# Redistribution of the last residual sums between the Pool and Vector engines, with filler transposes that keep the Tensor engine clocked up at phase changes

A Trainium2 kernel in raw Bass, reviewed for correctness before it was run.

## The reference

~~~python
import numpy as np
import jax
import jax.numpy as jnp
def _softmax(x, axis=-1):
    return jax.nn.softmax(x, axis=axis)
def _gelu(x):
    return jax.nn.gelu(x, approximate=True)
def _silu(x):
    return jax.nn.silu(x)
def _sigmoid(x):
    return jax.nn.sigmoid(x)
def _layernorm(x, axis=-1, eps=1e-05):
    m = jnp.mean(x, axis=axis, keepdims=True)
    v = jnp.var(x, axis=axis, keepdims=True)
    return (x - m) / jnp.sqrt(v + eps)
def _scatter_add(tgt, idx, src, axis=0):
    return tgt.at[idx].add(src)
def _segment_sum(src, seg, n):
    return jax.ops.segment_sum(src, seg, n)
kernel_name = 'mk_sandwich_d1_jaxref_r2_48c96b'
def setup_inputs(seed: int=0):
    np.random.seed(seed)
    _w = jnp.asarray
    def _L0_attn_setup():
        import jax, jax.numpy as jnp
        import numpy as np
        N = 64
        H = 512
        L = 1024
        BATCH = 8
        def _dplr_kernel(Bc, Cc, Pc, Qc, Lam, step, seq_len):
            z = jnp.exp(-2j * jnp.pi * jnp.arange(seq_len) / seq_len).astype(jnp.complex64)
            g = 2.0 / step * (1.0 - z) / (1.0 + z)
            cden = 1.0 / (g[:, None] - Lam[None, :])
            k00 = jnp.einsum('hn,ln->hl', Cc * Bc, cden)
            k01 = jnp.einsum('hn,ln->hl', Cc * Pc, cden)
            k10 = jnp.einsum('n,ln->l', Qc * Bc, cden)
            k11 = jnp.einsum('n,ln->l', Qc * Pc, cden)
            at_roots = 2.0 / (1.0 + z) * (k00 - k01 * (k10 / (1.0 + k11)))
            return jnp.fft.ifft(at_roots, axis=-1).real
        key = jax.random.key(seed)
        ks = jax.random.split(key, 12)
        s = 1.0 / np.sqrt(N)
        n = jnp.arange(N, dtype=jnp.float32)
        return {'r': jax.random.normal(ks[0], (BATCH, L, H), dtype=jnp.float32), 'B_re': jax.random.normal(ks[1], (N,), dtype=jnp.float32) * s, 'B_im': jax.random.normal(ks[2], (N,), dtype=jnp.float32) * s, 'C_re': jax.random.normal(ks[3], (H, N), dtype=jnp.float32) * s, 'C_im': jax.random.normal(ks[4], (H, N), dtype=jnp.float32) * s, 'P_re': jax.random.normal(ks[5], (N,), dtype=jnp.float32) * s, 'P_im': jax.random.normal(ks[6], (N,), dtype=jnp.float32) * s, 'Q_re': jax.random.normal(ks[7], (N,), dtype=jnp.float32) * s, 'Q_im': jax.random.normal(ks[8], (N,), dtype=jnp.float32) * s, 'diag_re': -0.5 * jnp.ones((N,), dtype=jnp.float32), 'diag_im': jnp.pi * (n - N / 2.0), 'step': jnp.array([0.001], dtype=jnp.float32), 'D': jnp.zeros((1,), dtype=jnp.float32)}
    _L0_attn_in = _L0_attn_setup()
    def _L0_ffn_setup():
        import jax, jax.numpy as jnp
        import numpy as np
        from jax import lax
        T, B, I, M, O = (128, 64, 512, 512, 512)
        def _xavier(key, shape):
            fan_out, fan_in = shape
            limit = float(np.sqrt(6.0 / (fan_in + fan_out)))
            return jax.random.uniform(key, shape, jnp.float32, -limit, limit)
        key = jax.random.key(seed)
        ks = jax.random.split(key, 9)
        x = jax.random.normal(ks[0], (T, B, I), jnp.float32)
        return {'x': x, 'wf': _xavier(ks[1], (M, I)), 'uf': _xavier(ks[2], (M, M)), 'bf': jnp.zeros((M,), jnp.float32), 'wi': _xavier(ks[3], (M, I)), 'ui': _xavier(ks[4], (M, M)), 'bi': jnp.zeros((M,), jnp.float32), 'wc': _xavier(ks[5], (M, I)), 'uc': _xavier(ks[6], (M, M)), 'bc': jnp.zeros((M,), jnp.float32), 'wo': _xavier(ks[7], (O, I)), 'uo': _xavier(ks[8], (O, M)), 'bo': jnp.zeros((O,), jnp.float32), 'in_c': jnp.zeros((M,), jnp.float32)}
    _L0_ffn_in = _L0_ffn_setup()
    _d = {'L0_attn_r': _L0_attn_in['r'], 'L0_attn_B_re': _L0_attn_in['B_re'], 'L0_attn_B_im': _L0_attn_in['B_im'], 'L0_attn_C_re': _L0_attn_in['C_re'], 'L0_attn_C_im': _L0_attn_in['C_im'], 'L0_attn_P_re': _L0_attn_in['P_re'], 'L0_attn_P_im': _L0_attn_in['P_im'], 'L0_attn_Q_re': _L0_attn_in['Q_re'], 'L0_attn_Q_im': _L0_attn_in['Q_im'], 'L0_attn_diag_re': _L0_attn_in['diag_re'], 'L0_attn_diag_im': _L0_attn_in['diag_im'], 'L0_attn_step': _L0_attn_in['step'], 'L0_attn_D': _L0_attn_in['D'], 'L0_ffn_wf': _L0_ffn_in['wf'], 'L0_ffn_uf': _L0_ffn_in['uf'], 'L0_ffn_bf': _L0_ffn_in['bf'], 'L0_ffn_wi': _L0_ffn_in['wi'], 'L0_ffn_ui': _L0_ffn_in['ui'], 'L0_ffn_bi': _L0_ffn_in['bi'], 'L0_ffn_wc': _L0_ffn_in['wc'], 'L0_ffn_uc': _L0_ffn_in['uc'], 'L0_ffn_bc': _L0_ffn_in['bc'], 'L0_ffn_wo': _L0_ffn_in['wo'], 'L0_ffn_uo': _L0_ffn_in['uo'], 'L0_ffn_bo': _L0_ffn_in['bo'], 'L0_ffn_in_c': _L0_ffn_in['in_c']}
    _x0 = _d['L0_attn_r']
    _d['L0_attn_r'] = jax.random.normal(jax.random.fold_in(jax.random.key(seed), 1), (8, 2048, 512), dtype=_x0.dtype)
    del _x0
    return _d
def reference(L0_attn_r, L0_attn_B_re, L0_attn_B_im, L0_attn_C_re, L0_attn_C_im, L0_attn_P_re, L0_attn_P_im, L0_attn_Q_re, L0_attn_Q_im, L0_attn_diag_re, L0_attn_diag_im, L0_attn_step, L0_attn_D, L0_ffn_wf, L0_ffn_uf, L0_ffn_bf, L0_ffn_wi, L0_ffn_ui, L0_ffn_bi, L0_ffn_wc, L0_ffn_uc, L0_ffn_bc, L0_ffn_wo, L0_ffn_uo, L0_ffn_bo, L0_ffn_in_c):
    def _L0_attn_ref(r, B_re, B_im, C_re, C_im, P_re, P_im, Q_re, Q_im, diag_re, diag_im, step, D):
        import jax, jax.numpy as jnp
        import numpy as np
        N = 64
        H = 512
        L = 1024
        BATCH = 8
        def _dplr_kernel(Bc, Cc, Pc, Qc, Lam, step, seq_len):
            z = jnp.exp(-2j * jnp.pi * jnp.arange(seq_len) / seq_len).astype(jnp.complex64)
            g = 2.0 / step * (1.0 - z) / (1.0 + z)
            cden = 1.0 / (g[:, None] - Lam[None, :])
            k00 = jnp.einsum('hn,ln->hl', Cc * Bc, cden)
            k01 = jnp.einsum('hn,ln->hl', Cc * Pc, cden)
            k10 = jnp.einsum('n,ln->l', Qc * Bc, cden)
            k11 = jnp.einsum('n,ln->l', Qc * Pc, cden)
            at_roots = 2.0 / (1.0 + z) * (k00 - k01 * (k10 / (1.0 + k11)))
            return jnp.fft.ifft(at_roots, axis=-1).real
        step_c = jnp.maximum(step[0], 1e-06)
        Bc = B_re + 1j * B_im
        Cc = C_re + 1j * C_im
        Pc = P_re + 1j * P_im
        Qc = Q_re + 1j * Q_im
        Lam = diag_re + 1j * diag_im
        seq_len = r.shape[1]
        K = _dplr_kernel(Bc, Cc, Pc, Qc, Lam, step_c, seq_len)
        nfft = 2 * seq_len
        Kf = jnp.fft.rfft(K, n=nfft, axis=-1)
        uf = jnp.fft.rfft(r, n=nfft, axis=1)
        h1 = jnp.fft.irfft(uf * Kf.T[None], n=nfft, axis=1)[:, :seq_len]
        y1 = h1 + D[0] * r
        return jax.nn.gelu(y1, approximate=False)
    def _L0_ffn_ref(x, wf, uf, bf, wi, ui, bi, wc, uc, bc, wo, uo, bo, in_c):
        import jax, jax.numpy as jnp
        import numpy as np
        from jax import lax
        T, B, I, M, O = (128, 64, 512, 512, 512)
        def _xavier(key, shape):
            fan_out, fan_in = shape
            limit = float(np.sqrt(6.0 / (fan_in + fan_out)))
            return jax.random.uniform(key, shape, jnp.float32, -limit, limit)
        batch = x.shape[1]
        c0 = jnp.broadcast_to(in_c, (batch, in_c.shape[0]))
        def step(c, xt):
            ft = jax.nn.sigmoid(xt @ wf.T + c @ uf.T + bf)
            it = jax.nn.sigmoid(xt @ wi.T + c @ ui.T + bi)
            gt = jnp.tanh(xt @ wc.T + c @ uc.T + bc)
            c = ft * c + it * gt
            return (c, None)
        c_final, _ = lax.scan(step, c0, x)
        h = jnp.tanh(jnp.einsum('tbi,oi->tbo', x, wo) + c_final @ uo.T + bo)
        return h
    x = L0_attn_r
    x = x + _layernorm(_L0_attn_ref(_layernorm(x, axis=-1), L0_attn_B_re, L0_attn_B_im, L0_attn_C_re, L0_attn_C_im, L0_attn_P_re, L0_attn_P_im, L0_attn_Q_re, L0_attn_Q_im, L0_attn_diag_re, L0_attn_diag_im, L0_attn_step, L0_attn_D), axis=-1)
    x = x + _layernorm(_L0_ffn_ref(_layernorm(x, axis=-1), L0_ffn_wf, L0_ffn_uf, L0_ffn_bf, L0_ffn_wi, L0_ffn_ui, L0_ffn_bi, L0_ffn_wc, L0_ffn_uc, L0_ffn_bc, L0_ffn_wo, L0_ffn_uo, L0_ffn_bo, L0_ffn_in_c), axis=-1)
    return x
_drawn_inputs = setup_inputs
def setup_inputs(seed=0):
    import zlib
    import numpy as np
    out = dict(_drawn_inputs(seed))
    spreads = {'L0_attn_diag_re': (-0.5, 0.2),
     'L0_ffn_bf': (0.0, 0.664),
     'L0_ffn_bi': (0.0, 0.591),
     'L0_ffn_bc': (0.0, 0.1),
     'L0_ffn_bo': (0.0, 0.1),
     'L0_ffn_in_c': (0.0, 0.8)}
    factors = {'L0_attn_P_re': 3.212, 'L0_attn_P_im': 3.288, 'L0_attn_Q_re': 3.388, 'L0_attn_Q_im': 3.861}
    for name, (base, spread) in spreads.items():
        noise = np.random.default_rng([zlib.crc32(name.encode()), seed]).standard_normal(out[name].shape)
        drawn = base * np.exp(spread * noise) if base else spread * noise
        out[name] = jnp.asarray(drawn.astype(out[name].dtype))
    for name, factor in factors.items():
        out[name] = (out[name] * factor).astype(out[name].dtype)
    return out
~~~

## The kernel before

This version passed the check below.

Parts that the change does not touch are left out, as marked.

~~~python
import numpy as np
import concourse.bass as bass
from concourse import mybir
from contextlib import ExitStack
F32 = mybir.dt.float32
F16 = mybir.dt.float16
I32 = mybir.dt.int32
ALU = mybir.AluOpType
ACT = mybir.ActivationFunctionType
AX = mybir.AxisListType
MUL, ADD, SUB, MAX = ALU.mult, ALU.add, ALU.subtract, ALU.max
L, B, H, N = 2048, 8, 512, 64
NK = 16
G = 32
NG = H // G
EPS = 1e-5
WORDS = 53204
BACK = 2.0 ** -6
SM_PB = 0
SM_STEP = SM_PB + 8 * 65
SM_D = SM_STEP + 1
SM_BIAS = SM_D + 1
SM_INC = SM_BIAS + 12
SM_BO = SM_INC + 4
SM_COS = SM_BO + 512
SM_SIN = SM_COS + 16
SM_ID = SM_SIN + 16
SM_DM = SM_ID + 128
SM_ONE = SM_DM + 64
SM_MH = SM_ONE + 128
SM_END = SM_MH + 1
KERNEL = {n: i + 1 for i, n in enumerate("ksum inv0 e0t inv1 V Gp kv kdg kdg2".split())}
KERNEL.update({n: i + 1 for i, n in enumerate("id64 dr2 di2 OE0 OE1 V2 Gs".split())})
PARTS = [(0, 0), (0, 1), (1, 0)]
# ... lines 35 to 42 left out
class Chain:
    def __init__(self, engine, sems, name):
        self.engine, self.sems, self.name = engine, sems, name
        self.last, self.count = None, {}
    def __call__(self, name=None):
        if self.last:
            self.engine.wait_ge(self.sems[self.last], self.count[self.last])
        self.last = name or self.name
        self.count[self.last] = self.count.get(self.last, 0) + 1
        return self.engine.e
TODO = {2: "inverse0", 3: "square0", 4: "square1", 5: "square2", 6: "square3", 7: "square4", 8: "square5", 9: "square6", 10: "square7", 11: "parts"}
PIECES_0 = [(-1, 0, G)] + [(k, 0, G) for k in range(5)] + [(5, 0, 16), (5, 16, 32)] + [(6, 8 * i, 8 * i + 8) for i in range(4)]
PIECES = PIECES_0[:6] + [(5, a, b) for a, b in ((0, 12), (12, 24), (24, 32))] + [(6, a, b) for a, b in ((0, 6), (6, 12), (12, 17), (17, 22), (22, 27), (27, 32))]
NP = len(PIECES)
CONVS = [2] * 16
CONV_AT = [range(sum(CONVS[:j]), sum(CONVS[:j + 1])) for j in range(16)]
NORM_FIRST = [0, 4, 1, 5, 6, 7]
EARLY = {10: (0, 1, 2), 11: (3, 4), 12: (5, 6, 7), 13: (8, 9), 14: (10, 11), 15: (12, 13)}
EARLY_ACT = {11: (0, 1, 2, 3, 4), 12: (5, 6, 7), 13: (8, 9), 14: (10, 11), 15: (12, 13)}
def rows_of(k):
    return 6 if k >= 14 else 4 if k < 5 else 5
def norm_place(n):
    return NORM_FIRST.index(n) if n < 8 else n - 2
def pieces(g):
    return PIECES if g else PIECES_0
def piece_base(g):
    return len(PIECES_0) + NP * (g - 1) if g else 0
def piece_done(g, k):
    return piece_base(g) + max(i for i, p in enumerate(pieces(g)) if p[0] == k) + 1
def low_base(m):
    return 7 * min(m, 7) + (min(m, 7) + 1) // 2 + 4 * max(m - 7, 0)
def high_base(m):
    return 2 * low_base(min(m, 7)) + 4 * max(m - 7, 0)
def cut_place(m, f):
    return (0, 7, 1, 2, 3, 4, 5, 6).index(f) if m < 7 and m % 2 == 0 else f
def stored(m):
    return 32 * min(m + 1, 7) + 16 * max(m - 6, 0)
# ... lines 80 to 99 left out
            else:
                places = [("hi", f, n, 6 + f) for f in range(4)] + [("lo", f, n, 7 + f) for f in range(4)]
            if n in (5, 9):
                places += [("start", f, n, 11 + f) for f in range(4)]
        for step, f, i, j in places:
            at[i, j].append((step, n, f))
    for steps in at.values():
        steps.sort(key=lambda x: 2 * cut_place(2 * (x[1] // 4) + x[1] % 2, x[2]) + (x[0] == "lo") if x[0] in ("hi", "lo") else -1)
    return at
WEIGHTS_AT = weight_places()
def win_used(n):
    g, r = divmod(n, 4)
    if r < 2:
        return ("acc", 4 * (g + 1)) if r and g < 3 else ("w_max", 4 * (2 * g + r + 1))
    return "w_lo", low_base(2 * g + r - 1)
NU = 32
GROUPS = 6 * NU
PAIRS = 64
POOL_PAIRS = PAIRS - 3
TOTAL = GROUPS + PAIRS
PROD = {1: (0, 0, 0, 0), 2: (1, 0, 2, 1), 3: (2, 3, 2, 6), 4: (6, 1, 2, 2), 5: (3, 2, 0, 3), 6: (4, 2, 2, 4), 7: (5, 3, 0, 5)}
CHUNKS = (0, 2, 1, 3)
ORDER = [(b, j) for b in range(7) for j in (0, 1)] + [(7, 0), (0, 2), (7, 1), (0, 3)] + [(b, j) for b in range(1, 8) for j in (2, 3)]
def unit(u):
    return ORDER[u]
def unit_at(j, b):
    return ORDER.index((b, j))
def last_unit(u):
    b, j = unit(u)
    return unit_at(j, b - 1) if b else unit_at(j - 2, 7)
JORDER = (2, 3, 0, 1)
BORDER = (7, 0, 1, 2, 3, 4, 5, 6)
LAST_AT = tuple(GROUPS + 16 * i - 2 for i in range(4))
def place(n):
    return n + 2 * sum(n >= a for a in LAST_AT)
def head_unit(U):
    return unit_at(JORDER[U // 8], BORDER[U % 8])
LOADED = [U for U in range(NU) if U % 8 or U >= 16]
PLAIN_UNITS = 2
PLAIN_PAIRS = tuple(m for m in range(PAIRS) if head_unit(m // 2) < PLAIN_UNITS)
PLAIN = tuple(range(6 * PLAIN_UNITS)) + tuple(GROUPS + m for m in PLAIN_PAIRS)
WHOLE = {(0, 0): 0, (1, 0): 1, (1, 1): 2}
# ... lines 142 to 157 left out
STEADY = {
# ... lines 159 to 161 left out
SPECIAL = {
# ... lines 163 to 181 left out
POOL_SUMS = (2, 16, 17, 18, 19)
# ... lines 183 to 193 left out
DVE_AT, ACT_AT = prep_schedule("dve"), prep_schedule("act")
NZ, NRB, NXR = 5, 6, 4
def s4_lstm_program(nc, x, xr, xg, wts, cst, small, four, out):
    ctx = ExitStack()
    with ctx:
        big = ctx.enter_context(nc.sbuf_tensor("big", [128, WORDS], F32))
        bank = [ctx.enter_context(nc.psum_tensor(f"bank{i}", [128, 512], F32)) for i in range(8)]
        kpad = nc.dram_tensor("kpad", (H, 256), F32, kind="Internal")
        yd = nc.dram_tensor("yd", (NG, 128, B, NK, G), F32, kind="Internal").ap()
        wg = nc.dram_tensor("wg", (7, 128, 2, 7, 512), F16, kind="Internal").ap()
        w12d = nc.dram_tensor("w12d", (4, 128, 2, 512), F16, kind="Internal").ap()
        wd = nc.dram_tensor("wd", (128, 2, 4, 512), F16, kind="Internal").ap()
        accd = nc.dram_tensor("accd", (3, 128, 512), F32, kind="Internal").ap()
        xtd = nc.dram_tensor("xtd", (NU - 2, 128, 4, 2, 4, 256), F16, kind="Internal").ap()
        x1d = nc.dram_tensor("x1d", (NU, 2, 128, 2, 512), F32, kind="Internal").ap()
        cfd = nc.dram_tensor("cfd", (2, 128, 4096), F16, kind="Internal").ap()
        names = ("sm cst four kp xt0 xt1 xt2 u00 u01 u02 u03 u10 u11 u12 u13 u20 u21 u22 u23 T0 T1 T2 y0 y1 w wd wu "
                 "pl dv ac pk ak_ it2 den1 den2 dr di E sig1 sig2 sig3 sig4 E0 neg ET CF fac e0 sq sqo as_ ak kw "
                 "KL kd kmax kmx Gm C16 gs kparts w12 C16h "
                 "rows aggr sqs var eps mv "
                 "sub nrm subc nrmc stin st sthi stlo om omhi omlo cv gl "
                 "w_max w_m w_t w_scl w_sum w_hi w_lo acc accs "
                 "wx wc "
                 "yl xl0 xl1 xl2 xl3 xq0 xq1 xq2 xq3 xs0 xs1 yc "
                 "pr ag1 rp r1 yu x1 ag2 r2 x2 ss xh xlo fb "
                 "pb pa p3 p6 p7 k5 ka k6 u1 u2 ga fc ig cn cs chi clo cfd0 cfd1 "
                 "ls wq pre th hag rhm hn hres hfin").split()
        s = {n: ctx.enter_context(nc.semaphore(f"s_{n}")) for n in names}
        for i in range(NXR):
            s[f"xr{i}"] = ctx.enter_context(nc.semaphore(f"s_xr{i}"))
        for i in range(NRB):
            s[f"rb{i}"] = ctx.enter_context(nc.semaphore(f"s_rb{i}"))
# ... lines 226 to 236 left out
        invS = take(4)
        ident = sm[:, SM_ID:SM_ID + 128]
        one = sm[:, SM_ONE:SM_ONE + 128]
        mhalf = sm[:, SM_MH:SM_MH + 1]
# ... lines 241 to 271 left out
        Y = [take(4096).rearrange("p (b k h) -> p b k h", b=8, k=16) for _ in range(2)]
# ... lines 273 to 287 left out
        SUMMED = {3: 1, 4: 2, 5: 4, 6: 3}
# ... lines 289 to 298 left out
        EL = take(2048).rearrange("p (k n) -> p k n", k=16)
        KL = take(2048).rearrange("p (k n) -> p k n", k=16)
        ET = KL
# ... lines 302 to 307 left out
        CF = take(4)
        hc = take(6)
        Er2 = take(256).rearrange("p (a n) -> p a n", a=2)
        EE = [take(256).rearrange("p (a n) -> p a n", a=2) for _ in range(2)]
        LT = take(512).rearrange("p (a n) -> p a n", a=4)
        OE = take(512).rearrange("p (a f s) -> p a f s", a=2, f=2)
        V = take(128)
# ... lines 315 to 321 left out
        PB = sm[:, SM_PB:SM_PB + 520].rearrange("p (r n) -> p r n", r=8)
# ... lines 323 to 341 left out
        FOUR = [(o_, f) for o_ in range(2) for f in range(2)]
        bS, bM, bC = bank[0:2], bank[2:4], bank[4:7]
        NC = len(bC)
# ... lines 345 to 354 left out
        WX, WC = [quarters(a) for a in wx_at], [quarters(a) for a in wc_at]
# ... lines 356 to 434 left out
        def sync_program(e):
# ... lines 436 to 473 left out
            for k in range(16):
# ... lines 475 to 479 left out
                if k in (1, 4, 6, 8, 9):
                    load_u((4, 1, 5, 2, 3)[(1, 4, 6, 8, 9).index(k)])
                if k == 12:
                    load_T(0, 0)
# ... lines 484 to 489 left out
            for i in range(1, NG + 1):
                def weights(j):
                    for step, n, f in WEIGHTS_AT[i, j]:
# ... lines 493 to 498 left out
                        if step == "lo" and f in (3, 6, 7):
                            w.wait_ge(s["w_hi"], high_base(m) + (cut_place(m, f) + 1) * (2 if m < 7 else 1))
                            w.wait_ge(s["w_lo"], low_base(m) + cut_place(m, f) + 1)
                            if f == 7:
                                e.dma_start(w12d[m // 2], wq16[1][:, :, 2]).then_inc(s["w12"], 16)
# ... lines 504 to 550 left out
            def load_x1(v, c):
                b, j = unit(v)
                if 1 <= v <= PLAIN_UNITS:
                    w.wait_ge(s["x2"], 4 * (v - 1) + CHUNKS.index(c) + 1)
                    w.wait_ge(s["xl%d" % c], 32 * v)
                elif v:
# ... lines 557 to 644 left out
            for c in CHUNKS:
                load_x1(1, c)
            w.wait_ge(s["w_lo"], low_base(8))
            w.wait_ge(s["wd"], stored(7))
            w.wait_ge(s["fb"], 12)
# ... lines 650 to 674 left out
            def load_rb(m):
                if m < NRB:
                    w.wait_ge(s["p7"], before(GROUPS - 2 + m // 2))
                else:
                    w.wait_ge(s[f"rb{m % NRB}"], 32 * (m // NRB))
                e.dma_start(rb[m % NRB], x1d[head_unit(m // 2), m % 2]).then_inc(s[f"rb{m % NRB}"], 16)
            def load_last(i):
                j = JORDER[i]
# ... lines 683 to 690 left out
            e.dma_start(Uo, wd).then_inc(s["wu"], 16)
            w.wait_ge(s["chi"], state_parts(NU - 2))
            w.wait_ge(s["clo"], state_parts(NU - 2))
            for l in range(2):
                e.dma_start(Wq[l].rearrange("p q k f -> p q (k f)"), wg[6][:, l]).then_inc(s["wq"], 16)
            load_xu(0)
            load_rb(0)
            load_rb(1)
            load_xu(1)
            load_rb(2)
            load_rb(3)
            load_xu(2)
            load_rb(4)
            load_rb(5)
            w.wait_ge(s["p7"], before(GROUPS))
            e.dma_start(f16(x1_at + 7168, 512), w12d[3].rearrange("p l x -> p (l x)")).then_inc(s["w12"], 16)
            load_xu(3)
            ready = NXR
            for m in range(PAIRS):
                U, p = divmod(m, 2)
                b, j = unit(head_unit(U))
                o = out[b, 512 * j:512 * j + 512, :].rearrange("(r p t) o -> p t r o", r=2, p=2)[p]
                if m < PAIRS - 1:
                    if m < POOL_PAIRS:
                        w.wait_ge(s["hres"], m + 1)
                    else:
                        w.wait_ge(s["hfin"], m - POOL_PAIRS + 1)
                    e.dma_start(o, rb[m % NRB]).then_inc(s[f"rb{m % NRB}"], 16)
                else:
                    for r in range(2):
                        w.wait_ge(s["hfin"], PAIRS - 1 - POOL_PAIRS + r + 1)
                        e.dma_start(o[:, r], rb[m % NRB][:, r]).then_inc(s[f"rb{m % NRB}"], 16)
                if m >= 2 and m + 4 < PAIRS:
                    load_rb(m + 4)
                if m in (6, 22):
                    load_last((m - 6) // 16 + 2)
                if m % 2 and ready < len(LOADED) and LOADED[ready - NXR] <= (m + 1) // 2:
                    load_xu(ready)
                    ready += 1
            for k in range(NRB):
                w.wait_ge(s[f"rb{k}"], 32 * len(range(k, PAIRS, NRB)) + (16 if k == (PAIRS - 1) % NRB else 0))
            w.wait_ge(s["wd"], stored(7))
            w.wait_ge(s["kp"], 16)
        def pool_program(e):
            w = Engine(e)
            c = Chain(w, s, "pl")
            def cmul(orr, oi, ar, ai, br_, bi_, w1, w2, name=None):
                c().tensor_tensor(w1, ar, br_, MUL).then_inc(s["pl"], 1)
                c().tensor_tensor(w2, ai, bi_, MUL).then_inc(s["pl"], 1)
# ... lines 740 to 803 left out
            for o_, (wr, wi) in enumerate(((Br, Bi), (Pr, Pi))):
                sgn = 1.0 - 2.0 * o_
                ha, hb, hn = (hc[:, 3 * o_ + r:3 * o_ + r + 1] for r in range(3))
                scaled(ha[0:64], col(wr)[0:64], sgn)
                scaled(ha[64:128], col(wi)[64:128], sgn)
                scaled(hb[0:64], col(wi)[0:64], sgn)
                scaled(hb[64:128], col(wr)[64:128], -sgn)
                scaled(hn, hb, -1.0)
                for f, (p_, q_) in enumerate(((ha, hb), (hn, ha))):
                    scaled(LT[:, 2 * o_ + f, 0:64], dmod, p_)
                    scaled(LT[:, 2 * o_ + f, 64:128], dmod, q_, "fac" if o_ and f else None)
# ... lines 815 to 862 left out
            def quarter_sums(n):
                m = 2 * (n // 4) + n % 2
                w.wait_ge(s["w"], 16 * (n + 1))
                w.wait_ge(s["w_hi"], high_base(m))
                w.wait_ge(s["w_lo"], low_base(m))
                for o, p0, p1 in ((Wt[0], W12, W11), (Wt[1], W22, Wt[0]), (Wt[2], W21, Wt[1])):
                    ws().tensor_tensor(o, p0, p1, SUB).then_inc(s["w_sum"], 1)
            def last_sum(n):
                m = 2 * (n // 4) + n % 2
                if m % 2 == 0:
                    w.wait_ge(s["w_hi"], high_base(m) + 2 * cut_place(m, 7) + 2)
                    w.wait_ge(s["w_lo"], low_base(m) + cut_place(m, 7) + 1)
                ws().tensor_tensor(W12, W22, W12, SUB).then_inc(s["w_sum"], 1)
            for i in range(1, NG - 1):
# ... lines 877 to 889 left out
            def rates_together():
# ... lines 891 to 895 left out
                rp("r1").tensor_scalar(mean, mean, -1.0, None, MUL).then_inc(s["r1"], 3)
                rp.count["r1"] = 4
            rate(0, "1")
            rates_together()
# ... lines 900 to 909 left out
                rate(4 * v + 3, "2")
                if v in POOL_SUMS:
                    rows_sums(w, ps, v, 1)
            def head_rates(m):
                st = hst[:, m % 4]
                var = st[:, :, 7]
                w.wait_ge(s["hag"], 2 * m + 2)
                rp().tensor_scalar(var, var, EPS, None, ADD).then_inc(s["rp"], 1)
                rp().tensor_tensor(var, var, mhalf.to_broadcast([128, 2]), ALU.pow).then_inc(s["rp"], 1)
                for r in range(2):
                    rp("rhm").tensor_scalar(st[:, r, 6:7], st[:, r, 6:7], st[:, r, 7:8], -1.0, MUL, MUL).then_inc(s["rhm"], 1)
            def head_sum(m):
                o = rb[m % NRB].rearrange("p r o -> p (r o)")
                w.wait_ge(s["hn"], 2 * m + 2)
                w.wait_ge(s[f"rb{m % NRB}"], 32 * (m // NRB) + 16)
                e.tensor_tensor(o, zh[m % NZ].rearrange("p q t -> p (q t)"), o, ADD).then_inc(s["hres"], 1)
            for m in range(PAIRS):
                head_rates(m)
                if 1 <= m <= POOL_PAIRS:
                    head_sum(m - 1)
        def act_program(e):
            w = Engine(e)
            c = Chain(w, s, "ac")
            w.wait_ge(s["sm"], 16)
            e.activation(id64, ident, ACT.Copy, scale=64.0).then_inc(s["ak_"], 1)
            w.wait_ge(s["dr"], 1)
            e.activation(q1, dr, ACT.Square).then_inc(s["ak_"], 1)
            w.wait_ge(s["di"], 1)
            e.activation(q3, di, ACT.Square).then_inc(s["ak_"], 1)
            def samples():
                for q in range(4):
                    bk = bank[6 + q % 2]
                    w.wait_ge(s["E"], q + 1)
                    e.activation(ET[:, 4 * q:4 * q + 4, :], bk[:, :].rearrange("p (k n) -> p k n", k=4), ACT.Copy).then_inc(s["ET"], 1)
            def total(k, b, NB):
                w.wait_ge(s[f"xt{k % 3}"], 16 * (k // 3 + 1))
                c().activation(waste, xt[k % 3][:, b, :], ACT.Copy, accum_out=sums[:, k % 2, 0, b - NB:b - NB + 1]).then_inc(s["ac"], 1)
            def mean(k, NB):
                i = k % 2
# ... lines 949 to 975 left out
            for k in range(16):
                NB = rows_of(k)
# ... lines 978 to 999 left out
                if k == 10:
                    w.wait_ge(s["gs"], 1)
                    w.wait_ge(s["neg"], 1)
                    w.wait_ge(s["ak_"], KERNEL["Gs"])
# ... lines 1004 to 1020 left out
            def conv(g, h):
                if h % 4 == 3:
                    n = 8 * g + h // 4
                    w.wait_ge(s["cv"], G * g + h + 1)
                    w.wait_ge(s["gs"], 1)
                    if g >= 2:
                        w.wait_ge(s[f"y{g % 2}"], 16 * (g // 2))
                    oy = Y[g % 2].rearrange("p b k h -> p k b h")[:, :, :, h - 3:h + 1]
                    e.activation(oy, bC[n % NC][:, :].rearrange("p (h k b) -> p k b h", h=4, b=8), ACT.Gelu, scale=scale[:, 8:9]).then_inc(s["gl"], 1)
            for i in range(1, NG + 1):
                for j in range(16):
# ... lines 1032 to 1037 left out
                    for step, n, f in WEIGHTS_AT[i, j]:
                        if step == "lo" and n < 15:
                            m = 2 * (n // 4) + n % 2
                            w.wait_ge(s["w_hi"], high_base(m) + 2 * cut_place(m, f) + 1)
                            w.wait_ge(s["w_lo"], low_base(m) + cut_place(m, f))
                            e.activation(wbank.rearrange("p (k o) -> p k o", k=2), cut_quarter(f, 0), ACT.Copy).then_inc(s["w_hi"], 1)
                        if step == "hi":
# ... lines 1045 to 1085 left out
            def prepare(step, v):
# ... lines 1087 to 1089 left out
                elif step in (4, 5, 8, 11):
                    norm2(n + (4, 5, 8, 11).index(step))
                elif v < PLAIN_UNITS:
                    high(i + (6, 7, 12, 13).index(step))
                else:
                    high(i + (6, 7, 9, 10, 12, 13, 14, 15).index(step))
            def state_high(u, place):
                b, j = unit(u)
# ... lines 1098 to 1172 left out
            def head_room(m):
                if m < 3:
                    w.wait_ge(s[("fc", "ig", "cn")[m]], (2 * NU, 4 * NU, 2 * NU)[m])
                elif m < NZ:
                    w.wait_ge(s["clo"], state_parts(NU - 1))
                else:
                    w.wait_ge(s["hres"], m - NZ + 1)
            def head_first(m):
                n = GROUPS + m
                w.wait_ge(s["pa"], n + 1)
                head_room(m)
                e.activation(zh[m % NZ][:, 0::2, :], bank_a(n)[:, :].rearrange("p (q t) -> p q t", q=2), ACT.Copy).then_inc(s["ka"], 1)
            def head_tanh(m):
                n, z = GROUPS + m, zh[m % NZ]
# ... lines 1187 to 1201 left out
            def head_norm(m):
                st = hst[:, m % 4]
                for r in range(2):
                    zr = zh[m % NZ][:, 2 * r:2 * r + 2]
                    w.wait_ge(s["rhm"], 2 * m + r + 1)
                    e.activation(zr, zr, ACT.Identity, bias=st[:, r, 6:7], scale=st[:, r, 7:8]).then_inc(s["hn"], 1)
            for n in range(TOTAL + 3):
                u, gi = divmod(n, 6)
# ... lines 1210 to 1260 left out
            for k in range(NRB):
                w.wait_ge(s[f"rb{k}"], 32 * len(range(k, PAIRS, NRB)) + (16 if k == (PAIRS - 1) % NRB else 0))
        def dve_program(e):
            w = Engine(e)
# ... lines 1265 to 1347 left out
            def kernel_max():
# ... lines 1349 to 1352 left out
                c().tensor_scalar(m3.bitcast(I32), m3.bitcast(I32), 0x7F800000, None, ALU.bitwise_and).then_inc(s["dv"], 1)
                c("kmx").tensor_scalar(dg[0:3, 4:7], ident[0:3, 0:3], m3, None, MUL).then_inc(s["kmx"], 1)
            def kernel_scales():
                v, rv, rk, y, m, g2 = (scale[:, i:i + 1] for i in (0, 3, 5, 6, 7, 9))
# ... lines 1357 to 1363 left out
                c().tensor_scalar(m, y, v, 32.0, MUL, MUL).then_inc(s["dv"], 1)
                c("gs").reciprocal(scale[:, 8:9], y).then_inc(s["gs"], 1)
            def kernel_parts():
                y, m = (scale[:, i:i + 1] for i in (6, 7))
# ... lines 1368 to 1385 left out
            for k in range(16):
                NB = rows_of(k)
# ... lines 1388 to 1447 left out
            for i in range(1, NG + 1):
                for j in range(16):
# ... lines 1450 to 1453 left out
                    for step, n, f in WEIGHTS_AT[i, j]:
# ... lines 1455 to 1467 left out
                        if step == "most4":
                            w.wait_ge(s["w_t"], 2 * g + 2)
                            S = scl[:, 0, g:g + 1]
# ... lines 1471 to 1481 left out
                        if step == "lo":
                            w.wait_ge(s["w_hi"], high_base(m) + (cut_place(m, f) + 1) * (2 if m < 7 else 1))
                            w.wait_ge(s["w_scl"], g + 1)
                            if m == 7:
                                e.scalar_tensor_tensor(wout[:, 1, part], win[:, part], scl[:, 1, g:g + 1], wout[:, 0, part], MUL, SUB).then_inc(s["w_lo"], 1)
                            else:
                                if f in SUMMED:
                                    w.wait_ge(s["w_sum"], 4 * m + SUMMED[f])
                                e.scalar_tensor_tensor(cut_quarter(f, 1), wsrc[f], scl[:, 1, g:g + 1], wbank.rearrange("p (k o) -> p k o", k=2), MUL, SUB).then_inc(s["w_lo"], 1)
            pr = Chain(w, s, "pr")
            w.wait_ge(s["gl"], 8 * (NG - 1))
# ... lines 1493 to 1533 left out
            def prepare(step, v):
# ... lines 1535 to 1537 left out
                elif step in (4, 5, 6, 10):
                    add(n + (4, 5, 6, 10).index(step))
                elif step in (9, 13):
                    if v not in POOL_SUMS:
                        rows_sums(w, ss, v, (9, 13).index(step))
                elif v < PLAIN_UNITS:
                    low(i + (7, 8, 14, 15).index(step))
                else:
                    low(i + (7, 8, 11, 12, 14, 15, 16, 17).index(step))
            cs = Chain(w, s, "cs")
            def split(u, q, src, r):
# ... lines 1549 to 1616 left out
            def head_sixth(m):
                n, i, p = GROUPS + m, m // 16, m % 2
                w.wait_ge(s["p6"], before(n + 1))
                if m >= NZ:
                    w.wait_ge(s["hres"], m - NZ + 1)
                cu = f32(cu_block(i, 1, p), 256)
                e.tensor_tensor(zh[m % NZ][:, 1, :], bank_a(n)[:, 0:256], cu, ADD).then_inc(s["k6"], 1)
            def head_fifth(m):
                n, i, p = GROUPS + m, m // 16, m % 2
                w.wait_ge(s["pb"], n + 1)
                if m < 3:
                    w.wait_ge(s[("fc", "ig", "cn")[m]], (2 * NU, 4 * NU, 2 * NU)[m])
                elif m < NZ:
                    w.wait_ge(s["clo"], state_parts(NU - 1))
                else:
                    w.wait_ge(s["hres"], m - NZ + 1)
                w.wait_ge(s["u1"], closed(place(LAST_AT[i]) - 1))
                w.wait_ge(s["u2"], closed(place(LAST_AT[i]) - 1))
                cu = f32(cu_block(i, 3, p), 256)
                e.tensor_tensor(zh[m % NZ][:, 3, :], bank_b(n)[:, 256:512], cu, ADD).then_inc(s["k5"], 1)
            def head_stat(m, r):
                st = hst[:, m % 4, r]
                w.wait_ge(s["th"], m + 1 + (r if m == PAIRS - 1 else 0))
                if m >= 4:
                    w.wait_ge(s["hn"], 2 * m - 6)
                hv().bn_stats(st[:, 0:6], zh[m % NZ][:, 2 * r:2 * r + 2].rearrange("p q t -> p (q t)")).then_inc(s["pr"], 1)
                hv("hag").bn_aggr(st[:, 6:8], st[:, 0:6]).then_inc(s["hag"], 1)
            def head_state(i):
                if i < 2:
# ... lines 1646 to 1650 left out
                    hv().memset(f32(cu_zero(i), 256), 0.0).then_inc(s["pr"], 1)
                    w.wait_ge(s["pr"], hv.count["pr"])
                for p in range(2):
                    for r in range(2):
# ... lines 1655 to 1658 left out
            for n in range(TOTAL + 3):
                u, gi = divmod(n, 6)
                m = n - GROUPS
                if 1 <= u <= NU and 2 <= gi <= 4:
                    state_sums(u - 1, gi - 2)
                if 0 <= m - 1 < PAIRS and n - 1 not in PLAIN:
                    head_sixth(m - 1)
                if n < GROUPS + 6:
# ... lines 1667 to 1670 left out
                if n < GROUPS + 6:
                    for step, v in DVE_AT[n, 1]:
                        prepare(step, v)
                if 0 <= m - 2 < PAIRS and m != PAIRS:
                    head_stat(m - 2, 0)
                if 1 <= n <= TOTAL and n - 1 not in PLAIN:
                    w.wait_ge(s["p3"], before(n))
                    w.wait_ge(s["ka"], before(n))
                    w.wait_ge(s["k6"], before(n))
                    z = zt[(n - 1) % 3] if n <= GROUPS else zh[(m - 1) % NZ]
                    e.tensor_tensor(z[:, 0:2, :], bank_b(n - 1)[:, :].rearrange("p (q t) -> p q t", q=2), z[:, 0:2, :], ADD).then_inc(s["u1"], 1)
                if n % 3 == 1 and 2 <= n <= GROUPS + 1:
                    new_state(n - 2)
                if 0 <= m - 2 < PAIRS and m != PAIRS:
                    head_stat(m - 2, 1)
                if 0 <= m < PAIRS and n not in PLAIN:
                    head_fifth(m)
                if n < GROUPS + 6:
                    for step, v in DVE_AT[n, 2]:
                        prepare(step, v)
                if 1 <= n <= TOTAL and n - 1 not in PLAIN:
                    w.wait_ge(s["p7"], before(n))
                    w.wait_ge(s["k5"], before(n))
                    e.tensor_tensor(z[:, 2:4, :], bank_a(n - 1)[:, 0:256].unsqueeze(1).to_broadcast([128, 2, 256]), z[:, 2:4, :], ADD).then_inc(s["u2"], 1)
                if m == PAIRS:
                    head_stat(m - 2, 0)
                    head_stat(m - 2, 1)
                if n in LAST_AT:
                    head_state(LAST_AT.index(n))
                if n < GROUPS + 6:
                    for step, v in DVE_AT[n, 3]:
                        prepare(step, v)
            for m in range(POOL_PAIRS, PAIRS - 1):
                o = rb[m % NRB].rearrange("p r o -> p (r o)")
                w.wait_ge(s["hn"], 2 * m + 2)
                w.wait_ge(s[f"rb{m % NRB}"], 32 * (m // NRB) + 16)
                e.tensor_tensor(o, zh[m % NZ].rearrange("p q t -> p (q t)"), o, ADD).then_inc(s["hfin"], 1)
            m = PAIRS - 1
            w.wait_ge(s[f"rb{m % NRB}"], 32 * (m // NRB) + 16)
            for r in range(2):
                w.wait_ge(s["hn"], 2 * m + r + 1)
                o = rb[m % NRB][:, r]
                e.tensor_tensor(o, zh[m % NZ][:, 2 * r:2 * r + 2].rearrange("p q t -> p (q t)"), o, ADD).then_inc(s["hfin"], 1)
        def pe_program(e):
            w = Engine(e)
            for q in range(4):
                bk = bank[6 + q % 2]
                w.wait_ge(s["sq"], 1)
                w.wait_ge(s["sm"], 16)
                if q >= 2:
                    w.wait_ge(s["ET"], q - 1)
                for i in range(4):
                    ins = e.transpose(bk[:, i * 128:(i + 1) * 128], EL[:, 4 * q + i, :], ident)
                    if i == 3:
                        ins.then_inc(s["E"], 1)
# ... lines 1726 to 1840 left out
            w.wait_ge(s["E0"], 1)
            e.transpose(bank[4][:, 0:128], E0, ident).then_inc(s["pk"], 1)
            square(0)
            w.wait_ge(s["KL"], 1)
# ... lines 1845 to 1848 left out
            square(2)
            samples()
            square(3)
            square(4)
            w.wait_ge(s["kmax"], 1)
            w.wait_ge(s["ak_"], KERNEL["OE1"])
            e.transpose(bank[7][0:3, 0:128], dg[:, 0:3], ident).then_inc(s["pk"], 1)
            square(5)
            square(6)
            w.wait_ge(s["kmx"], 1)
            e.matmul(bank[7][:, 128:131], one[0:3, :], dg[0:3, 4:7], start=True, stop=True).then_inc(s["pk"], 1)
            for k in sorted(EARLY):
                for j in EARLY[k]:
                    state_in(j)
                    state_high(j)
                    state_low(j)
                    if j < len(PIECES_0):
                        outm(0, j)
            state_in(14)
            state_high(14)
            state_low(14)
            w.wait_ge(s["gs"], 1)
            def weights(step, n):
                g = n // 4
                if step == "turn":
                    w.wait_ge(s["w_m"], 6 * g + 1)
                    w.wait_ge(s["w_lo"], low_base(2 * g))
                    e.transpose(wbank[0:1, 0:128], mx[:, 0:1], ident).then_inc(s["w_t"], 1)
                if step == "spread":
                    w.wait_ge(s["w_m"], 6 * g + 3)
                    e.matmul(wbank[:, 0:1], one[0:1, :], mx[0:1, 10:11], start=True, stop=True).then_inc(s["w_t"], 1)
            state_in(15)
            for i in range(1, NG + 1):
                for j in range(16):
                    if i < NG and j < 15:
                        state_high(15 * i + j)
                    for h in CONV_AT[j]:
                        conv_input(i - 1, h)
                    if i < NG and j < 15:
                        state_low(15 * i + j)
                    if i < NG and j < 14:
                        state_in(15 * i + j + 1)
                    elif i + 1 < NG and j == 15:
                        state_in(15 * (i + 1))
                    for h in CONV_AT[j]:
                        conv_state(i - 1, h)
                    if i < NG and j < NP:
                        outm(i, j)
                    for step, n, f in WEIGHTS_AT[i, j]:
                        weights(step, n)
            w.wait_ge(s["gl"], 8 * NG)
            w.wait_ge(s["stlo"], 15 * NG)
            w.wait_ge(s["omlo"], piece_base(NG))
            w.wait_ge(s["w_scl"], 4)
            w.wait_ge(s["accs"], 16 * 4)
            for g in range(3):
                for m in range(4):
                    e.matmul(bank[0][:, 4 * g + m:4 * g + m + 1], fbs[:, g, 128 * m:128 * m + 128], one[:, 0:1], start=True, stop=True).then_inc(s["fb"], 1)
            for i in range(first_item(1)):
                v, p, k = item(i)
                w.wait_ge(s["x2"], 2 * p + k + 1)
                for kt in range(4):
                    ins = e.transpose(bank[2 + i][:, kt * 128:(kt + 1) * 128], source(i)[:, kt * 128:(kt + 1) * 128], ident)
                    if kt == 3:
                        ins.then_inc(s["fb"], 1)
            w.wait_ge(s["yc"], 3)
            w.wait_ge(s["xlo"], first_item(1))
            def plain(n, r, o, sem):
                u, gi = divmod(n, 6)
                a, g = divmod(gi, 3)
                w.wait_ge(s["wx"], 16 * (6 if g == 2 else 4))
                if r:
                    w.wait_ge(s["w12"], 16 * (6 if g == 2 else 5))
                for h in range(2):
                    w.wait_ge(s[f"xq{h}"], 32 * u)
                    for k in range(2):
                        for kt in range(2):
                            for lw, lx in PARTS:
                                end = k == 1 and kt == 1 and (lw, lx) == PARTS[-1]
                                part = WX[2 * g + lw][:, WHOLE[k, r]] if (k, r) in WHOLE else WX12[g][:, lw]
                                ins = e.matmul(o[:, 256 * h:256 * h + 256], part[:, kt, 128 * a:128 * a + 128], slot[u % 2][:, h, lx, 2 * k + kt, :],
                                               start=(h == 0 and k == 0 and kt == 0 and (lw, lx) == PARTS[0]), stop=end, skip_group_check=True)
                                if end and h:
                                    ins.then_inc(s[sem], 1)
# ... lines 1933 to 1975 left out
            def head_product(m, k, o, sem=None):
# ... lines 1977 to 1979 left out
                if U in LOADED:
                    r = LOADED.index(U)
                    b = r % NXR
                    w.wait_ge(s[f"xr{b}"], 48 * (r // NXR + 1))
# ... lines 1984 to 1997 left out
            def head_plain(m, r, o, sem):
                U, p = divmod(m, 2)
                i = LOADED.index(U)
                b = i % NXR
                w.wait_ge(s["wq"], 32)
# ... lines 2003 to 2031 left out
            for n in range(TOTAL + 1):
                if n in LAST_AT:
                    last_state(LAST_AT.index(n))
                if n < TOTAL:
                    A, Bn = bank_a(n), bank_b(n)
# ... lines 2037 to 2068 left out
_WN = ["wf", "uf", "wi", "ui", "wc", "uc", "wo", "uo"]
def kernel(**inputs):
# ... lines 2071 to 2108 left out
    for name, arr in (("x", x), ("xr", xr), ("xg", xg), ("wts", wts), ("cst", cst), ("small", small), ("four", four)):
        arrays[name] = arr
        args.append(nc.dram_tensor(name, arr.shape, _mybir.dt.from_np(arr.dtype), kind="ExternalInput").ap())
    out = nc.dram_tensor("out", (B, L, H), F32, kind="ExternalOutput").ap()
# ... lines 2113 to 2116 left out
~~~

## The change

The tail of the head is rebalanced: Pool adds the residual for pairs 0 to 60 and for pair 62, while the Vector engine adds pair 61 and the two halves of pair 63, and the stores go out in the order 61, 63, 62. The Vector engine holds its own tail until Pool has produced every normalisation rate. On the Tensor engine, short runs of identity transposes into bank 7 fill the waits before the convolution phase and before the recurrence, so that the array does not fall back to its slow clock. The wait on `gs`, moved earlier, and a new wait on `w_lo` mark where bank 7 is free.

~~~diff
--- before.py
+++ after.py
@@ -114,9 +114,9 @@
     return "w_lo", low_base(2 * g + r - 1)
 NU = 32
 GROUPS = 6 * NU
 PAIRS = 64
-POOL_PAIRS = PAIRS - 3
+POOL_PAIRS = tuple(range(PAIRS - 3)) + (PAIRS - 2,)
 TOTAL = GROUPS + PAIRS
 PROD = {1: (0, 0, 0, 0), 2: (1, 0, 2, 1), 3: (2, 3, 2, 6), 4: (6, 1, 2, 2), 5: (3, 2, 0, 3), 6: (4, 2, 2, 4), 7: (5, 3, 0, 5)}
 CHUNKS = (0, 2, 1, 3)
 ORDER = [(b, j) for b in range(7) for j in (0, 1)] + [(7, 0), (0, 2), (7, 1), (0, 3)] + [(b, j) for b in range(1, 8) for j in (2, 3)]
@@ -705,21 +705,21 @@
             w.wait_ge(s["p7"], before(GROUPS))
             e.dma_start(f16(x1_at + 7168, 512), w12d[3].rearrange("p l x -> p (l x)")).then_inc(s["w12"], 16)
             load_xu(3)
             ready = NXR
-            for m in range(PAIRS):
+            for m in tuple(range(PAIRS - 2)) + (PAIRS - 1, PAIRS - 2):
                 U, p = divmod(m, 2)
                 b, j = unit(head_unit(U))
                 o = out[b, 512 * j:512 * j + 512, :].rearrange("(r p t) o -> p t r o", r=2, p=2)[p]
                 if m < PAIRS - 1:
-                    if m < POOL_PAIRS:
-                        w.wait_ge(s["hres"], m + 1)
+                    if m in POOL_PAIRS:
+                        w.wait_ge(s["hres"], POOL_PAIRS.index(m) + 1)
                     else:
-                        w.wait_ge(s["hfin"], m - POOL_PAIRS + 1)
+                        w.wait_ge(s["hfin"], 1)
                     e.dma_start(o, rb[m % NRB]).then_inc(s[f"rb{m % NRB}"], 16)
                 else:
                     for r in range(2):
-                        w.wait_ge(s["hfin"], PAIRS - 1 - POOL_PAIRS + r + 1)
+                        w.wait_ge(s["hfin"], r + 2)
                         e.dma_start(o[:, r], rb[m % NRB][:, r]).then_inc(s[f"rb{m % NRB}"], 16)
                 if m >= 2 and m + 4 < PAIRS:
                     load_rb(m + 4)
                 if m in (6, 22):
@@ -924,10 +924,11 @@
                 w.wait_ge(s[f"rb{m % NRB}"], 32 * (m // NRB) + 16)
                 e.tensor_tensor(o, zh[m % NZ].rearrange("p q t -> p (q t)"), o, ADD).then_inc(s["hres"], 1)
             for m in range(PAIRS):
                 head_rates(m)
-                if 1 <= m <= POOL_PAIRS:
+                if 1 <= m <= PAIRS - 3:
                     head_sum(m - 1)
+            head_sum(PAIRS - 2)
         def act_program(e):
             w = Engine(e)
             c = Chain(w, s, "ac")
             w.wait_ge(s["sm"], 16)
@@ -1699,13 +1700,14 @@
                     head_state(LAST_AT.index(n))
                 if n < GROUPS + 6:
                     for step, v in DVE_AT[n, 3]:
                         prepare(step, v)
-            for m in range(POOL_PAIRS, PAIRS - 1):
-                o = rb[m % NRB].rearrange("p r o -> p (r o)")
-                w.wait_ge(s["hn"], 2 * m + 2)
-                w.wait_ge(s[f"rb{m % NRB}"], 32 * (m // NRB) + 16)
-                e.tensor_tensor(o, zh[m % NZ].rearrange("p q t -> p (q t)"), o, ADD).then_inc(s["hfin"], 1)
+            m = PAIRS - 3
+            o = rb[m % NRB].rearrange("p r o -> p (r o)")
+            w.wait_ge(s["rhm"], 2 * PAIRS)
+            w.wait_ge(s["hn"], 2 * m + 2)
+            w.wait_ge(s[f"rb{m % NRB}"], 32 * (m // NRB) + 16)
+            e.tensor_tensor(o, zh[m % NZ].rearrange("p q t -> p (q t)"), o, ADD).then_inc(s["hfin"], 1)
             m = PAIRS - 1
             w.wait_ge(s[f"rb{m % NRB}"], 32 * (m // NRB) + 16)
             for r in range(2):
                 w.wait_ge(s["hn"], 2 * m + r + 1)
@@ -1863,12 +1865,16 @@
                     state_high(j)
                     state_low(j)
                     if j < len(PIECES_0):
                         outm(0, j)
+            def keep_busy(count):
+                for _ in range(count):
+                    e.transpose(bank[7][:, 0:128], ident, ident)
+            w.wait_ge(s["gs"], 1)
+            keep_busy(8)
             state_in(14)
             state_high(14)
             state_low(14)
-            w.wait_ge(s["gs"], 1)
             def weights(step, n):
                 g = n // 4
                 if step == "turn":
                     w.wait_ge(s["w_m"], 6 * g + 1)
@@ -1877,8 +1883,9 @@
                 if step == "spread":
                     w.wait_ge(s["w_m"], 6 * g + 3)
                     e.matmul(wbank[:, 0:1], one[0:1, :], mx[0:1, 10:11], start=True, stop=True).then_inc(s["w_t"], 1)
             state_in(15)
+            keep_busy(5)
             for i in range(1, NG + 1):
                 for j in range(16):
                     if i < NG and j < 15:
                         state_high(15 * i + j)
@@ -1903,15 +1910,18 @@
             w.wait_ge(s["accs"], 16 * 4)
             for g in range(3):
                 for m in range(4):
                     e.matmul(bank[0][:, 4 * g + m:4 * g + m + 1], fbs[:, g, 128 * m:128 * m + 128], one[:, 0:1], start=True, stop=True).then_inc(s["fb"], 1)
+            w.wait_ge(s["w_lo"], low_base(7))
             for i in range(first_item(1)):
+                keep_busy((24, 7, 10, 0)[i])
                 v, p, k = item(i)
                 w.wait_ge(s["x2"], 2 * p + k + 1)
                 for kt in range(4):
                     ins = e.transpose(bank[2 + i][:, kt * 128:(kt + 1) * 128], source(i)[:, kt * 128:(kt + 1) * 128], ident)
                     if kt == 3:
                         ins.then_inc(s["fb"], 1)
+            keep_busy(8)
             w.wait_ge(s["yc"], 3)
             w.wait_ge(s["xlo"], first_item(1))
             def plain(n, r, o, sem):
                 u, gi = divmod(n, 6)
~~~

## The check

The check is the build for the chip, then a run in the instruction-level simulator with its race detector on. The run must end, and the outputs must be finite and agree with the reference within bounds. The ways it can end:

A. it passes
B. a data race: two accesses to the same memory (SBUF, PSUM or DRAM) that nothing orders, a PSUM bank conflict among them
C. a semaphore race: a wait that different increments can meet, or an increment or clear that is not ordered with a wait and can change what the wait sees
D. deadlock or hang: instructions wait on each other for ever, whether the build finds the cycle, the simulator stops, or the run times out
E. NaN or inf turns up in an output or on the way
F. wrong values: finite, but they differ from the reference by more than the check allows
G. a read of memory that was never written or still holds another tile's data, or an access out of bounds
H. the build refuses the kernel: no space, an operand or instruction that the hardware rules do not allow, or a check of the builder such as low-precision accumulation
I. the chip stops the program with an error

## The review, before the run

**Tail counts.** `POOL_PAIRS` is now 0..60 plus 62, so `hres` ends at 62.
- Pool's loop runs `head_sum(m - 1)` for m = 1..61, which covers pairs 0..60. After `head_rates(63)` it runs `head_sum(62)`.
- Sync waits `POOL_PAIRS.index(m) + 1`, which is m+1 up to pair 60 and 62 for pair 62.
- Vector increments `hfin` once for pair 61 and twice for pair 63. Sync waits 1, then `r + 2` = 2 and 3. These match.
- `hres` has only Pool as producer and `hfin` only Vector, so no wait can be met by a foreign increment.

**Other `hres` waiters.** `head_room`, `head_sixth` and `head_fifth` wait for `m - NZ + 1`, at most 59. Pool still delivers the first 61 in pair order, so count 59 still means pair 58 is done.

**Store order 0..61, 63, 62.**
- `load_rb(m + 4)` fires for m = 2..59 only, so the swap does not touch it.
- `LOADED` has 30 entries, and the last `load_xu` is issued at m = 53.
- Pairs 61, 62 and 63 use `rb` slots 1, 2, 3 and `zh` slots 1, 2, 3, and none is reused afterwards.
- Load waits are 32·10+16 = 336 for all three. The final `rb` totals are unchanged, with the extra 16 on slot 3.

**Deadlock through `rhm`.** Vector now waits `s["rhm"]` ≥ 128. Pool gives two per pair, so 128 needs `head_rates(63)`, which needs `hag` ≥ 128. Vector issues `head_stat(63, ...)` at m = 65, inside `range(TOTAL + 3)` and before its tail. Pool's earlier `head_sum(60)` needs only Scalar's `hn` and a load. There is no cycle.

**Bank 7, first two fillers.** This place deserves the least trust, because some bank 7 users are left out.
- The visible users are the early transposes into `bank[6 + q % 2]` with Scalar's copies of them into `ET`, the `dg` transpose, the matmul into `bank[7][:, 128:131]`, and apparently `wbank`. Banks 0:2, 2:4 and 4:7 are taken by `bS`, `bM` and `bC`.
- `gs` comes from the last instruction of `kernel_scales`, after Vector's reads of the maxima.
- The old code also let the Tensor engine write this bank after `gs`, through "turn", though that write additionally waits on `w_m`.
- A `kernel_parts` read of bank 7 after `gs` would not be covered by the `gs` wait. However, the `dg` transpose already overwrites rows 0:3 of these columns, and the parts appear to work from SBUF.
- Scalar and Vector next use `wbank` after "turn" and "spread". Those follow the fillers in Tensor-engine order and signal through `w_t`.

**Moving the `gs` wait earlier.** Scalar waits `gs` at k = 10, before its `EARLY_ACT` work from k = 11. The Tensor engine's early state pieces depend on that work, so `gs` cannot depend on `state_in(14)`.

**Bank 7, fillers before the recurrence.**
- `low_base(7)` = 49 + 4 = 53, exactly the Vector reads of `wbank` for m = 0..6.
- For m = 7 Vector uses `wout` and `win`, and Scalar's copy into `wbank` is limited to `n < 15`.
- `w_scl` ≥ 4 covers the scale reads. All these producers run in the convolution loop, so the wait is met.
- The item transposes go to `bank[2 + i]`. The four-entry tuple fits `first_item(1)` = 4 (two p by two k), which means banks 2 to 5.

**PSUM state and operands.** Each filler is a complete fp32 transpose with no open group in bank 7, and its result is never read. The visible group in `plain` opens with `start=True`, so leftover bits do not matter. `ident` is loaded and is still needed by the surrounding item transposes. The repeated overwrites are on one in-order engine, as with accumulating matmuls.

**Numerics.** Pair 62 gets the same add on another engine.

**Build.** A leftover integer use of `POOL_PAIRS` in omitted code would fail, but every visible use was converted.

A 0.86, B 0.06, C 0.01, D 0.02, E 0.005, F 0.015, G 0.01, H 0.015, I 0.005

Forecast: A

## The result

The version passed the check. It also gave the right result on a Trainium2 chip.

## Why

The run ended, raised no race and matched the reference, and the version was also right on the chip. The printed lines account for the places at most risk.

**Who produces which count.** Pool runs `head_sum(m - 1)` for m = 1..61, then `head_sum(PAIRS - 2)`. So `hres` ends at 62, and the 62nd increment belongs to pair 62. Sync waits `POOL_PAIRS.index(m) + 1`, which is 62 for that pair. Had the old `m + 1` stayed, Sync would have waited for 63, a count nobody produces, and hung (not run). `hfin` comes from Vector alone: 1 for pair 61, then 2 and 3 for the halves of pair 63. Sync waits `1` and `r + 2`, in the same order.

**Slots.** The `zh` guards wait at most `hres` ≥ 63 − 5 + 1 = 59, and the first 61 increments still come in pair order. So 59 still means pair 58 has released the slot that pair 63 takes. Pairs 61, 62 and 63 use `rb` slots 1, 2 and 3, each with its load wait at 32·10 + 16 = 336. The swapped store order touches no `load_rb`, since `m + 4 < PAIRS` ends at m = 59.

**The new wait on `rhm`.** In Vector's code, `head_stat(63, ...)` comes in the loop trip n = GROUPS + 65, and `w.wait_ge(s["rhm"], 2 * PAIRS)` comes after that loop. In Pool's code, `head_rates(63)` comes before `head_sum(62)`. Vector waits for Pool's last rates, and those wait for `hag` increments that Vector has already issued. Placed ahead of `head_stat(63, ...)`, the wait would have closed a cycle (not run).

**Bank 7 before the convolutions.** The fillers follow `w.wait_ge(s["gs"], 1)`. The increment of `gs` is on the last instruction of `kernel_scales`, after the maxima were brought through bank 7. On the Tensor engine the matmul into `bank[7][:, 128:131]` precedes this wait, so the Tensor engine has already issued what `gs` visibly needs from it. In the printed lines bank 7, if `wbank` lies in it, is next used for "turn" and "spread", later in the same engine's order. The fillers write columns 0:128, so they miss columns 128:131, but on a chip a bank collision goes by bank and quadrant, not by columns.

**Bank 7 before the recurrence.** `low_base(7)` is 49 + 4 = 53: seven cuts for each of m = 0..6, plus one more for each of the four even m. Each of those Vector instructions reads `wbank`, and each first waits `w_hi`, so Scalar's copies into it are covered as well. For m = 7 Vector reads `win` and `wout` instead. The earlier `w_scl` ≥ 4 does not cover the last eight of these reads, those for m = 6, which themselves come after a wait for `w_scl` ≥ 4. The `w_lo` wait orders the fillers after the last of them.

**Values.** The filler results are never read. Each is a complete transpose, the groups visible in `plain` open with `start=True`, and pair 62 gets the same addition on another engine.

**Not settled.** That `wbank` lies in bank 7, what the left-out lines of `kernel_scales` and `kernel_parts` read, and which recurrence group first takes bank 7 are not printed. The pass fits the reading above but does not prove each step of it. Whether the fillers shorten the run is not shown either.

## On a chip

The chip run gave right values for this version, but neither run shows whether the fillers raise the array's clock. The Trainium skill's page "TensorE: Matmul & The Clock Gate" says that transpose mode does not count as busy time in the same way, so that aim stays open. The race detector raised no bank conflict; on a chip, staying clear of the bank collisions described in the skill's PSUM page rests on the semaphore waits in the code.

## The review in hindsight

The forecast was right. Two steps decided it. One was the order argument: "Vector issues `head_stat(63, ...)` at m = 65, inside `range(TOTAL + 3)` and before its tail", together with Pool's rates coming ahead of its last sum. The other was working out `low_base(7)` = 53 as exactly the Vector reads of `wbank` for m = 0..6.

There are two real gaps. For the last filler run, `keep_busy(8)` before the `yc` wait, the review never named the next user of bank 7. It looked at the producers before the fillers and at the accumulation bits, but not at what orders the first recurrence reader after them. The Tensor engine's own order covers its later writes, and a reader waiting for such a write is covered by that write's increment.

The step "the parts appear to work from SBUF" was also an inference. The printed line of `kernel_parts` shows only that `y` and `m` come from `scale`. The 0.06 kept on B was a fair price for that.

## What to carry to other kernels

When work moves between engines, recount each semaphore by producer and turn item numbers into positions in that producer's order, as `POOL_PAIRS.index(m) + 1` does. For a new wait, put the waiter and the producer in code order and check that everything the producer needs from the waiting engine, directly or through other engines, was issued before the waiter stops. Filler instructions whose result is never read still write memory, so check every other engine's last access to the bank they hit, reads and writes alike, and what orders it before them; then check the next user of the bank after them.
